# Routing phase: split-precision dispatch matmul, transposed combine weights halved over banks 5 and 7, and the semaphores around them

A Trainium2 kernel in raw Bass, reviewed for correctness before it was run.

## The reference

~~~python
import numpy as np
import jax
import jax.numpy as jnp
def _softmax(x, axis=-1):
    return jax.nn.softmax(x, axis=axis)
def _gelu(x):
    return jax.nn.gelu(x, approximate=True)
def _silu(x):
    return jax.nn.silu(x)
def _sigmoid(x):
    return jax.nn.sigmoid(x)
def _layernorm(x, axis=-1, eps=1e-05):
    m = jnp.mean(x, axis=axis, keepdims=True)
    v = jnp.var(x, axis=axis, keepdims=True)
    return (x - m) / jnp.sqrt(v + eps)
def _scatter_add(tgt, idx, src, axis=0):
    return tgt.at[idx].add(src)
def _segment_sum(src, seg, n):
    return jax.ops.segment_sum(src, seg, n)
kernel_name = 'mk_seq_preln_d1_jaxref_r8_f87ca2'
def setup_inputs(seed: int=0):
    np.random.seed(seed)
    _w = jnp.asarray
    def _L0_attn_setup():
        import jax, jax.numpy as jnp
        import numpy as np
        N_EMBD = 128
        BLOCK_SIZE = 256
        B = 8
        LN_EPS = 1e-05
        def _mlp(x, W1, b1, W2, b2):
            h = jax.nn.gelu(x @ W1 + b1, approximate=False)
            return h @ W2 + b2
        key = jax.random.key(seed)
        ks = jax.random.split(key, 14)
        C = N_EMBD
        std = 0.02
        d = {'x': jax.random.normal(ks[0], (B, BLOCK_SIZE, C), dtype=jnp.float32)}
        names = ['q', 'k', 'v']
        i = 1
        for n in names:
            d[f'W1{n}'] = jax.random.normal(ks[i], (C, C), dtype=jnp.float32) * std
            i += 1
            d[f'b1{n}'] = jnp.zeros((C,), dtype=jnp.float32)
            d[f'W2{n}'] = jax.random.normal(ks[i], (C, C), dtype=jnp.float32) * std
            i += 1
            d[f'b2{n}'] = jnp.zeros((C,), dtype=jnp.float32)
        d['ln_w'] = jnp.ones((C,), dtype=jnp.float32)
        d['ln_b'] = jnp.zeros((C,), dtype=jnp.float32)
        return d
    _L0_attn_in = _L0_attn_setup()
    def _L0_ffn_setup():
        import jax, jax.numpy as jnp
        import numpy as np
        EPS = 1e-12
        def rms_norm(t, gamma):
            n = jnp.maximum(jnp.linalg.norm(t, axis=-1, keepdims=True), EPS)
            scale = jnp.sqrt(jnp.asarray(t.shape[-1], t.dtype))
            return t / n * scale * gamma
        key = jax.random.key(seed)
        ks = jax.random.split(key, 4)
        b, s, d = (4, 512, 128)
        e, t = (8, 64)
        hidden = 4 * d
        return {'x': jax.random.normal(ks[0], (b, s, d), dtype=jnp.float32), 'gamma_x': jnp.ones((d,), dtype=jnp.float32), 'gamma_slot': jnp.ones((d,), dtype=jnp.float32), 'slot_embeds': jax.random.normal(ks[1], (e, t, d), dtype=jnp.float32), 'w1': jax.random.normal(ks[2], (d, hidden), dtype=jnp.float32) * (1.0 / np.sqrt(d)), 'w2': jax.random.normal(ks[3], (hidden, d), dtype=jnp.float32) * (1.0 / np.sqrt(hidden))}
    _L0_ffn_in = _L0_ffn_setup()
    _d = {'L0_attn_x': _L0_attn_in['x'], 'L0_attn_W1q': _L0_attn_in['W1q'], 'L0_attn_b1q': _L0_attn_in['b1q'], 'L0_attn_W2q': _L0_attn_in['W2q'], 'L0_attn_b2q': _L0_attn_in['b2q'], 'L0_attn_W1k': _L0_attn_in['W1k'], 'L0_attn_b1k': _L0_attn_in['b1k'], 'L0_attn_W2k': _L0_attn_in['W2k'], 'L0_attn_b2k': _L0_attn_in['b2k'], 'L0_attn_W1v': _L0_attn_in['W1v'], 'L0_attn_b1v': _L0_attn_in['b1v'], 'L0_attn_W2v': _L0_attn_in['W2v'], 'L0_attn_b2v': _L0_attn_in['b2v'], 'L0_attn_ln_w': _L0_attn_in['ln_w'], 'L0_attn_ln_b': _L0_attn_in['ln_b'], 'L0_ffn_gamma_x': _L0_ffn_in['gamma_x'], 'L0_ffn_gamma_slot': _L0_ffn_in['gamma_slot'], 'L0_ffn_slot_embeds': _L0_ffn_in['slot_embeds'], 'L0_ffn_w1': _L0_ffn_in['w1'], 'L0_ffn_w2': _L0_ffn_in['w2']}
    _x0 = _d['L0_attn_x']
    _d['L0_attn_x'] = jax.random.normal(jax.random.fold_in(jax.random.key(seed), 1), (8, 256, 128), dtype=_x0.dtype)
    del _x0
    return _d
def reference(L0_attn_x, L0_attn_W1q, L0_attn_b1q, L0_attn_W2q, L0_attn_b2q, L0_attn_W1k, L0_attn_b1k, L0_attn_W2k, L0_attn_b2k, L0_attn_W1v, L0_attn_b1v, L0_attn_W2v, L0_attn_b2v, L0_attn_ln_w, L0_attn_ln_b, L0_ffn_gamma_x, L0_ffn_gamma_slot, L0_ffn_slot_embeds, L0_ffn_w1, L0_ffn_w2):
    def _L0_attn_ref(x, W1q, b1q, W2q, b2q, W1k, b1k, W2k, b2k, W1v, b1v, W2v, b2v, ln_w, ln_b):
        import jax, jax.numpy as jnp
        import numpy as np
        N_EMBD = 128
        BLOCK_SIZE = 256
        B = 8
        LN_EPS = 1e-05
        def _mlp(x, W1, b1, W2, b2):
            h = jax.nn.gelu(x @ W1 + b1, approximate=False)
            return h @ W2 + b2
        Bsz, T, C = x.shape
        q = _mlp(x, W1q, b1q, W2q, b2q)
        k = _mlp(x, W1k, b1k, W2k, b2k)
        v = _mlp(x, W1v, b1v, W2v, b2v)
        scale = np.sqrt(N_EMBD * BLOCK_SIZE).astype(np.float32)
        scores = jnp.einsum('bid,bjd->bij', q, k) / scale
        mask = jnp.tril(jnp.ones((T, T), dtype=scores.dtype))
        scores = scores * mask
        out = jnp.einsum('bij,bjd->bid', scores, v)
        mu = jnp.mean(out, axis=-1, keepdims=True)
        var = jnp.mean(jnp.square(out - mu), axis=-1, keepdims=True)
        out = (out - mu) * jax.lax.rsqrt(var + LN_EPS) * ln_w + ln_b
        return out
    def _L0_ffn_ref(x, gamma_x, gamma_slot, slot_embeds, w1, w2):
        import jax, jax.numpy as jnp
        import numpy as np
        EPS = 1e-12
        def rms_norm(t, gamma):
            n = jnp.maximum(jnp.linalg.norm(t, axis=-1, keepdims=True), EPS)
            scale = jnp.sqrt(jnp.asarray(t.shape[-1], t.dtype))
            return t / n * scale * gamma
        b, s, d = x.shape
        e, t, _ = slot_embeds.shape
        xn = rms_norm(x, gamma_x)
        se = rms_norm(slot_embeds, gamma_slot)
        logits = jnp.einsum('bsd,etd->bset', xn, se)
        dispatch = jax.nn.softmax(logits, axis=1)
        slots = jnp.einsum('bsd,bset->betd', xn, dispatch)
        h = jax.nn.gelu(slots @ w1, approximate=False)
        processed = h @ w2
        combine = jax.nn.softmax(logits.reshape(b, s, e * t), axis=-1)
        out = jnp.einsum('bnd,bsn->bsd', processed.reshape(b, e * t, d), combine)
        return out
    x = L0_attn_x
    x = x + _L0_attn_ref(_layernorm(x, axis=-1), L0_attn_W1q, L0_attn_b1q, L0_attn_W2q, L0_attn_b2q, L0_attn_W1k, L0_attn_b1k, L0_attn_W2k, L0_attn_b2k, L0_attn_W1v, L0_attn_b1v, L0_attn_W2v, L0_attn_b2v, L0_attn_ln_w, L0_attn_ln_b)
    x = x + _L0_ffn_ref(_layernorm(x, axis=-1), L0_ffn_gamma_x, L0_ffn_gamma_slot, L0_ffn_slot_embeds, L0_ffn_w1, L0_ffn_w2)
    return x
_drawn_inputs = setup_inputs
def setup_inputs(seed=0):
    import zlib
    import numpy as np
    out = dict(_drawn_inputs(seed))
    spreads = {'L0_attn_b1q': (0.0, 0.1),
     'L0_attn_b2q': (0.0, 0.1),
     'L0_attn_b1k': (0.0, 0.1),
     'L0_attn_b2k': (0.0, 0.1),
     'L0_attn_b1v': (0.0, 0.1),
     'L0_attn_b2v': (0.0, 0.1),
     'L0_attn_ln_w': (1.0, 0.2),
     'L0_attn_ln_b': (0.0, 0.1),
     'L0_ffn_gamma_x': (1.0, 0.2),
     'L0_ffn_gamma_slot': (1.0, 0.2)}
    factors = {}
    for name, (base, spread) in spreads.items():
        noise = np.random.default_rng([zlib.crc32(name.encode()), seed]).standard_normal(out[name].shape)
        drawn = base * np.exp(spread * noise) if base else spread * noise
        out[name] = jnp.asarray(drawn.astype(out[name].dtype))
    for name, factor in factors.items():
        out[name] = (out[name] * factor).astype(out[name].dtype)
    return out
~~~

## The kernel before

This version passed the check below.

Parts that the change does not touch are left out, as marked.

~~~python
from contextlib import ExitStack
import concourse.bass as bass
from concourse import mybir
F32 = mybir.dt.float32
F32R = mybir.dt.float32r
ALU = mybir.AluOpType
ACT = mybir.ActivationFunctionType
AX = mybir.AxisListType
LN_EPS = 1e-5
RMS_EPS = 1e-12
HI, LO = 0, 1
ATTN, ROUTE, EXPERT = range(3)
def build(nc, x, W1q, b1q, W2q, b2q, W1k, b1k, W2k, b2k, W1v, b1v, W2v, b2v, ln_w, ln_b,
          gamma_x, gamma_slot, slot_embeds, w1, w2, out):
    B, T, C = x.shape
    P = 128
    NT = T // P
    E = slot_embeds.shape[0] * slot_embeds.shape[1]
    NE = E // P
    HID = w1.shape[1]
    NH = HID // P
    NG = 2
    GH = NH // NG
    assert C == P and NT == 2 and NE == 4 and NH == 4
    inv_scale = 1.0 / float((C * T) ** 0.5)
    SW = T + P
    X_GROUPS = [(0, 1), (1, 3), (3, 5), (5, B)]
# ... lines 28 to 30 left out
    with ctx:
        def sb(name, shape, dt=F32):
            return ctx.enter_context(nc.sbuf_tensor(name, [P] + list(shape), dt))
        def sem(name):
            return ctx.enter_context(nc.semaphore(name))
# ... lines 36 to 68 left out
        xT_s = sb("xT_s", [2, T], F32R)
        hidT = sb("hidT", [3, T])
        qkT = sb("qkT", [2, T])
        v_sb = sb("v_sb", [NT, C])
# ... lines 73 to 86 left out
        z_cur = sb("z_cur", [NT, C])
        x1_all = sb("x1_all", [B, NT, C])
        z_all = sb("z_all", [B, NT, C])
        zT_all = sb("zT_all", [B, 2, T], F32R)
        slots_all = sb("slots_all", [B, 2, E], F32R)
        CT_all = sb("CT_all", [B, NE, T])
        ZC_all = sb("ZC_all", [B, NT])
        rZC_all = sb("rZC_all", [B, NT])
        z_st = sb("z_st", [NT, C])
        zT_st = sb("zT_st", [2, T], F32R)
        nmC = sb("nmC", [NT])
        nmD = sb("nmD", [NE])
        ZD = sb("ZD", [NE])
        rZD = sb("rZD", [NE])
        Cx = sb("Cx", [NT, E])
        Dx = sb("Dx", [NE, T])
        Dn = sb("Dn", [NE, T])
        D_sb = sb("D_sb", [NT, E])
        CT_st = sb("CT_st", [NE, T])
        h_f = sb("h_f", [NG, GH, E])
        h_hi = sb("h_hi", [NG, GH, E], F32R)
        h_lo = sb("h_lo", [NG, GH, E], F32R)
        PT_sb = sb("PT_sb", [E])
        P_sb = sb("P_sb", [NE, C])
        out_sb = sb("out_sb", [NT, C])
        ps = ctx.enter_context(nc.psum_tensor("ps", [P, 8, 512], F32))
        xT_ps = ps[:, 0, 0:T]
        hqk_ps = ps[:, 1, :].rearrange("p (m t) -> p m t", m=2)
        hv_ps = ps[:, 2, 0:T]
        qk_ps = ps[:, 3, :].rearrange("p (m t) -> p m t", m=2)
        v_ps = ps[:, 4, 0:NT * C].rearrange("p (t c) -> p t c", t=NT)
        s_ps = ps[:, 5, 0:SW]
        a_ps = ps[:, 6, 0:NT * C].rearrange("p (t c) -> p t c", t=NT)
        zT_ps = ps[:, 7, 0:T]
        slotT_ps = ps[:, 0, :]
        L_ps = ps[:, 1:3, :]
        LT_ps = ps[:, 3:5, :].rearrange("p k (e t) -> p (k e) t", e=2)
        D_ps = ps[:, 5:7, :]
        CT_ps = ps[:, 5:7, :].rearrange("p k (e t) -> p (k e) t", e=2)
        slots_ps = ps[:, 0, :]
        h_ps = [ps[:, 3:5, :], ps[:, 1:3, :]]
        PT_ps = ps[:, 7, :]
        P_ps = ps[:, 5, :].rearrange("p (e c) -> p e c", e=NE)
        out_ps = ps[:, 6, 0:NT * C].rearrange("p (t c) -> p t c", t=NT)
        ld_x = [sem(f"ld_x{g}") for g in range(len(X_GROUPS))]
        ld_W1, ld_W2, ld_b1, ld_b2, ld_rows, ld_slot, ld_w = (
            sem("ld_W1"), sem("ld_W2"), sem("ld_b1"), sem("ld_b2"), sem("ld_rows"), sem("ld_slot"),
            sem("ld_w"))
        ident_set, mask_set, half_set, gelu_warmed = (
            sem("ident_set"), sem("mask_set"), sem("half_set"), sem("gelu_warmed"))
        W1_split, w_hi, w_lo, gg_set = sem("W1_split"), sem("w_hi"), sem("w_lo"), sem("gg_set")
        slot_sq_done, slot_ms_set, slot_r_set, slot_n_set = (
            sem("slot_sq_done"), sem("slot_ms_set"), sem("slot_r_set"), sem("slot_n_set"))
        slot_turned, slotT_hi, slotT_lo = sem("slot_turned"), sem("slotT_hi"), sem("slotT_lo")
        x_stats, x_moments, x_eps, x_rstd, x_nb_set = (
            sem("x_stats"), sem("x_moments"), sem("x_eps"), sem("x_rstd"), sem("x_nb_set"))
        xn_ready, x_turned, xT_hi, xT_lo = sem("xn_ready"), sem("x_turned"), sem("xT_hi"), sem("xT_lo")
        hid_mm, hid_ready = sem("hid_mm"), sem("hid_ready")
        qk_mm, qk_ready, v_mm, v_ready = sem("qk_mm"), sem("qk_ready"), sem("v_mm"), sem("v_ready")
        s_mm, s_ready, a_mm = sem("s_mm"), sem("s_ready"), sem("a_mm")
        a_stats, a_moments, a_eps, a_rstd, ac_ready = (
            sem("a_stats"), sem("a_moments"), sem("a_eps"), sem("a_rstd"), sem("ac_ready"))
        xb_ready, x1_ready = sem("xb_ready"), sem("x1_ready")
        z_stats, z_moments, z_u_set, z_w_set, z_rstd, z_ready = (
            sem("z_stats"), sem("z_moments"), sem("z_u_set"), sem("z_w_set"), sem("z_rstd"), sem("z_ready"))
        x1_saved, z_saved = sem("x1_saved"), sem("z_saved")
        z_turned, zT_hi, zT_lo = sem("z_turned"), sem("zT_hi"), sem("zT_lo")
        z_staged, zT_staged = sem("z_staged"), sem("zT_staged")
        LT_mm, L_mm, D_max, C_max = sem("LT_mm"), sem("L_mm"), sem("D_max"), sem("C_max")
        D_exp, C_exp, ZD_inv, ZC_inv, Dn_ready = (
            sem("D_exp"), sem("C_exp"), sem("ZD_inv"), sem("ZC_inv"), sem("Dn_ready"))
        D_turned, D_ready, C_turned, CT_ready = sem("D_turned"), sem("D_ready"), sem("C_turned"), sem("CT_ready")
        slots_mm, slots_hi, slots_lo = sem("slots_mm"), sem("slots_hi"), sem("slots_lo")
        CT_staged = sem("CT_staged")
        h_mm, h_ready, h_hi_ready, h_lo_ready, PT_mm = (
            sem("h_mm"), sem("h_ready"), sem("h_hi_ready"), sem("h_lo_ready"), sem("PT_mm"))
        PT_ready, P_turned, P_ready, out_mm, out_ready = (
            sem("PT_ready"), sem("P_turned"), sem("P_ready"), sem("out_mm"), sem("out_ready"))
        out_stored = sem("out_stored")
        block = ctx.enter_context(nc.Block())
        SCHEDULE = [(ATTN, -1, 4), (ATTN, 4, B - 1), (ATTN, B - 1, B + 1), (ROUTE, -1, 0), (ATTN, B + 1, B + 2),
                    (ROUTE, 0, 1), (ATTN, B + 2, B + 3), (ROUTE, 1, 2), (ROUTE, 2, B - 2),
                    (ROUTE, B - 2, B), (EXPERT, -1, 2), (EXPERT, 2, B - 1), (EXPERT, B - 1, B + 1)]
        LOOPS = [(ATTN, 4, B - 1), (ROUTE, 2, B - 2), (EXPERT, 2, B - 1)]
        def run(eng, phases, before):
            for part in SCHEDULE:
                phase, k0, k1 = part
                stages = phases[phase]
                if part in LOOPS:
                    before.get((phase, k0), lambda: None)()
                    if not stages:
                        continue
                    offsets = [o for o, _ in stages]
                    with eng.Fori(k0, k1) as k:
                        at = {o: in_register(eng, k + o, k0 + o, k1 - 1 + o) for o in range(min(offsets), max(offsets) + 2)}
                        for o, stage in stages:
                            stage(at[o], at[o + 1])
                else:
                    for k in range(k0, k1):
                        before.get((phase, k), lambda: None)()
                        for o, stage in stages:
                            if 0 <= k + o < B:
                                stage(k + o, k + o + 1)
        def in_register(eng, value, least, most):
            return eng.snap(eng.to_reg(value), min_val=least, max_val=most)
        def last_batch(b):
            return isinstance(b, int) and b == B - 1
        def freed(eng, semaphore, count):
            if not (isinstance(count, int) and count <= 0):
                eng.wait_ge(semaphore, count)
        def own_instruction(eng):
            eng.wait_ge(half_set, 1)
        @block.sync
        def _(sp):
# ... lines 201 to 214 left out
            def save_x1(b, n):
                own_instruction(sp)
                sp.wait_ge(x1_ready, n)
                sp.dma_start(x1_all[:, b], x1_cur[:, :, :]).then_inc(x1_saved, 16)
            def save_z(b, n):
                own_instruction(sp)
                sp.wait_ge(z_ready, n)
                sp.dma_start(z_all[:, b], z_cur[:, :, :]).then_inc(z_saved, 16)
            def stage_zT(b, n):
                own_instruction(sp)
                sp.wait_ge(zT_hi, n)
                sp.wait_ge(zT_lo, n)
                freed(sp, L_mm, b)
                sp.dma_start(zT_st[:, :, :].bitcast(F32), zT_all[:, b].bitcast(F32)).then_inc(zT_staged, 16)
            def stage_z(b, n):
                landed = 16 * n if isinstance(n, int) else in_register(sp, 16 * n, 16, 16 * B)
                own_instruction(sp)
                sp.wait_ge(z_saved, landed)
                freed(sp, slots_mm, b)
                sp.dma_start(z_st[:, :, :], z_all[:, b]).then_inc(z_staged, 16)
            def stage_CT(b, n):
                if last_batch(b):
                    return
                own_instruction(sp)
                sp.wait_ge(CT_ready, n)
                freed(sp, out_mm, b)
                sp.dma_start(CT_st[:, :, :], CT_all[:, b]).then_inc(CT_staged, 16)
            def store(b, n):
                own_instruction(sp)
                sp.wait_ge(out_ready, n)
                sp.dma_start(out_v[:, b], out_sb[:, :, :]).then_inc(out_stored, 16)
            run(sp, [[(-2, save_x1), (-2, save_z)], [(0, stage_z), (2, stage_zT)], [(0, stage_CT), (-1, store)]],
                {(ATTN, B - 1): lambda: stage_zT(0, 1)})
            sp.wait_ge(out_stored, 16 * B)
        @block.gpsimd
        def _(pool):
            nc.gpsimd.memset(minus_half[:, :], -0.5).then_inc(half_set, 1)
            nc.gpsimd.memset(ident[:, :], 0.0).then_inc(ident_set, 1)
            nc.gpsimd.memset(mask[:, :], inv_scale).then_inc(mask_set, 1)
            pool.wait_ge(ident_set, 1)
            nc.gpsimd.affine_select(out=ident[:, :], in_=ident[:, :], compare_op=ALU.not_equal, fill=1.0,
                                    base=0, pattern=[[-1, P]], channel_multiplier=1).then_inc(ident_set, 1)
            for row, b in ((b2v_row, b2v), (lnw_row, ln_w)):
                pool.dma_start(row[:, :], b.partition_broadcast(P)).then_inc(ld_rows, 16)
            def load_slots():
                pool.dma_start(slot_raw[:, :, :],
                               slot_embeds.rearrange("e t c -> (e t) c").rearrange("(k p) c -> p k c", p=P)
                               ).then_inc(ld_slot, 16)
                pool.dma_start(gx_col[:, :], gamma_x[:, None]).then_inc(ld_slot, 16)
                pool.dma_start(gs_col[:, :], gamma_slot[:, None]).then_inc(ld_slot, 16)
            def mask_triangles():
                pool.wait_ge(mask_set, 1)
                for c0 in (0, T):
                    tri = mask[:, c0:c0 + P]
                    nc.gpsimd.affine_select(out=tri, in_=tri, compare_op=ALU.is_ge, fill=0.0, base=0,
                                            pattern=[[1, P]], channel_multiplier=-1).then_inc(mask_set, 1)
            def x_rsqrt(g):
                b0, b1 = X_GROUPS[g]
                cols = slice(b0 * NT, b1 * NT)
                pool.wait_ge(half_set, 1)
                pool.wait_ge(x_moments, g + 1)
                nc.gpsimd.tensor_scalar(x_ve[:, cols], x_mv[:, b0:b1, :, 1].rearrange("p b t -> p (b t)"),
                                        LN_EPS, 1.0, ALU.add, ALU.mult).then_inc(x_eps, 1)
                pool.wait_ge(x_eps, g + 1)
                nc.gpsimd.tensor_tensor(x_rs[:, cols], x_ve[:, cols], minus_half[:, 0:(b1 - b0) * NT], ALU.pow
                                        ).then_inc(x_rstd, 1)
            def slot_rsqrt():
                pool.wait_ge(slot_ms_set, 1)
                nc.gpsimd.tensor_tensor(slot_r[:, :], slot_ms[:, :], minus_half[:, 0:NE], ALU.pow
                                        ).then_inc(slot_r_set, 1)
            def experts_rest(i, w_s, w_raw):
                pool.wait_ge(w_hi, i + 1)
                nc.gpsimd.tensor_tensor(w_s[:, LO], w_raw, w_s[:, HI].bitcast(F32), ALU.subtract).then_inc(w_lo, 1)
            def x_plus_bias(b, n):
                freed(pool, x1_ready, b)
                nc.gpsimd.tensor_tensor(xb[:, :, :], x_sb[:, b],
                                        lnb_row[:, :].unsqueeze(1).to_broadcast([P, NT, C]), ALU.add
                                        ).then_inc(xb_ready, 1)
            def a_rsqrt(b, n):
                own_instruction(pool)
                pool.wait_ge(a_moments, n)
                nc.gpsimd.tensor_scalar(a_ve[:, :], a_mv[:, :, 1], LN_EPS, 1.0, ALU.add, ALU.mult
                                        ).then_inc(a_eps, 1)
                pool.wait_ge(a_eps, n)
                freed(pool, x1_ready, b)
                nc.gpsimd.tensor_tensor(a_rs[:, :], a_ve[:, :], minus_half[:, 0:NT], ALU.pow).then_inc(a_rstd, 1)
            def z_rsqrt(b, n):
                pool.wait_ge(z_w_set, n)
                nc.gpsimd.tensor_tensor(z_rs[:, :], z_w[:, :], minus_half[:, 0:NT], ALU.pow).then_inc(z_rstd, 1)
            def z_normalise(b, n):
                landed = 16 * b if isinstance(b, int) else in_register(pool, 16 * b, 16, 16 * B)
                own_instruction(pool)
                pool.wait_ge(z_rstd, n)
                freed(pool, z_turned, b)
                freed(pool, z_saved, landed)
                for t in range(NT):
                    last = nc.gpsimd.tensor_scalar(z_cur[:, t], x1_cur[:, t], z_nm[:, t:t + 1], z_rs[:, t:t + 1],
                                                   ALU.add, ALU.mult)
                last.then_inc(z_ready, 1)
            def D_normalise(b, n):
                own_instruction(pool)
                pool.wait_ge(ZD_inv, n)
                freed(pool, D_turned, b)
                for e in range(NE):
                    last = nc.gpsimd.tensor_scalar(Dn[:, e], Dx[:, e], rZD[:, e:e + 1], 1.0, ALU.mult, ALU.mult)
                last.then_inc(Dn_ready, 1)
            def before_start():
                x_rsqrt(0)
                pool.dma_start(lnb_row[:, :], ln_b.partition_broadcast(P)).then_inc(ld_rows, 16)
            def before_0():
                x_rsqrt(1)
                mask_triangles()
            def before_1():
                pool.wait_ge(ld_rows, 48)
                load_slots()
                x_rsqrt(2)
            def before_2():
                experts_rest(0, w1_s, w1_raw[:, :])
            def before_3():
                x_rsqrt(3)
                slot_rsqrt()
            run(pool, [[(-1, x_plus_bias), (-2, z_rsqrt), (-2, z_normalise), (-1, a_rsqrt)],
                       [(1, D_normalise)], []],
                {(ATTN, -1): before_start, (ATTN, 0): before_0, (ATTN, 1): before_1, (ATTN, 2): before_2,
                 (ATTN, 3): before_3, (ATTN, B - 1): lambda: experts_rest(1, w2_s, w2_raw[:, :, :])})
        @block.scalar
        def _(act):
            act.wait_ge(half_set, 1)
            nc.scalar.activation(gelu_warm[:, :], minus_half[:, 0:1], ACT.Gelu).then_inc(gelu_warmed, 1)
            def x_group(g):
                act.wait_ge(ld_x[g], 16)
                act.wait_ge(x_rstd, g + 1)
# ... lines 347 to 354 left out
            def hidden_qk(b, n):
                freed(act, v_mm, b)
                act.wait_ge(hid_mm, 2 * b + 1)
                for m in range(2):
                    nc.scalar.activation(hidT[:, m], hqk_ps[:, m], ACT.Gelu, bias=b1_col[:, m:m + 1]
                                         ).then_inc(hid_ready, 1)
            def hidden_v(b, n):
                act.wait_ge(hid_mm, 2 * b + 2)
                nc.scalar.activation(hidT[:, 2], hv_ps, ACT.Gelu, bias=b1_col[:, 2:3]).then_inc(hid_ready, 1)
            def xT_round(b, n):
                act.wait_ge(x_turned, n)
                freed(act, hid_mm, 2 * b)
                nc.scalar.copy(xT_s[:, HI], xT_ps).then_inc(xT_hi, 1)
            def qk(b, n):
                act.wait_ge(qk_mm, n)
# ... lines 370 to 373 left out
            def zT_round(b, n):
                act.wait_ge(z_turned, n)
                nc.scalar.copy(zT_all[:, b, HI], zT_ps).then_inc(zT_hi, 1)
            def round_experts():
                act.wait_ge(ld_w, 32)
                nc.scalar.copy(w1_s[:, HI], w1_raw[:, :]).then_inc(w_hi, 1)
                nc.scalar.copy(w2_s[:, HI], w2_raw[:, :, :]).then_inc(w_hi, 1)
            def slot_squares():
                act.wait_ge(ld_slot, 48)
                for e in range(NE):
                    nc.scalar.activation(slot_sq[:, e], slot_raw[:, e], ACT.Square,
                                         accum_out=slot_ss[:, e:e + 1]).then_inc(slot_sq_done, 1)
            def slot_round():
                act.wait_ge(slot_turned, 1)
                act.wait_ge(gg_set, 1)
                nc.scalar.activation(slotT_s[:, HI], slotT_ps, ACT.Identity, scale=gg_col[:, 0:1]
                                     ).then_inc(slotT_hi, 1)
            def D_back(b, n):
                act.wait_ge(D_turned, n)
                freed(act, slots_mm, b)
                nc.scalar.copy(D_sb[:, :, :], D_ps).then_inc(D_ready, 1)
            def exp_D(b, n):
                act.wait_ge(D_max, n)
                freed(act, Dn_ready, b)
                freed(act, ZD_inv, b)
                for e in range(NE):
                    last = nc.scalar.activation(Dx[:, e], LT_ps[:, e], ACT.Exp, bias=nmD[:, e:e + 1],
                                                accum_out=ZD[:, e:e + 1])
                last.then_inc(D_exp, 1)
            def slots_round(b, n):
                act.wait_ge(slots_mm, n)
                nc.scalar.activation(slots_all[:, b, HI], slots_ps, ACT.Identity, scale=gx_col[:, 0:1]
                                     ).then_inc(slots_hi, 1)
            def exp_C(b, n):
                act.wait_ge(C_max, n)
                freed(act, C_turned, b)
                for t in range(NT):
                    last = nc.scalar.activation(Cx[:, t], L_ps[:, t], ACT.Exp, bias=nmC[:, t:t + 1],
                                                accum_out=ZC_all[:, b, t:t + 1])
                last.then_inc(C_exp, 1)
            def gelu_group(g):
                def stage(b, n):
                    act.wait_ge(h_mm, NG * b + g + 1)
                    freed(act, h_lo_ready, NG * b + g - 1)
                    nc.scalar.activation(h_f[:, g], h_ps[g], ACT.Gelu).then_inc(h_ready, 1)
                    act.wait_ge(h_ready, NG * b + g + 1)
                    freed(act, PT_mm, NG * b + g - 1)
                    nc.scalar.copy(h_hi[:, g], h_f[:, g]).then_inc(h_hi_ready, 1)
                return stage
            def P_copy(b, n):
                act.wait_ge(P_turned, n)
                freed(act, out_mm, b)
                nc.scalar.copy(P_sb[:, :, :], P_ps).then_inc(P_ready, 1)
            def before_0():
                x_group(1)
                act.wait_ge(ld_b1, 48)
                act.wait_ge(ld_b2, 32)
            def before_2():
                slot_squares()
                x_group(2)
            run(act, [[(1, x_normalise), (0, hidden_qk), (0, hidden_v), (-3, zT_round), (1, xT_round), (0, qk)],
                      [(0, D_back), (1, exp_D), (0, slots_round), (1, exp_C)],
                      [(1, gelu_group(0)), (1, gelu_group(1)), (0, P_copy)]],
                {(ATTN, -1): lambda: x_group(0), (ATTN, 0): before_0, (ATTN, 1): round_experts, (ATTN, 2): before_2,
                 (ATTN, 4): lambda: x_group(3), (ATTN, B - 1): slot_round})
        @block.vector
        def _(dve):
            def x_moments_of(g):
                b0, b1 = X_GROUPS[g]
                dve.wait_ge(ld_x[g], 16)
                for b in range(b0, b1):
# ... lines 445 to 460 left out
            def split_W1():
                dve.wait_ge(ld_W1, 48)
                nc.vector.tensor_copy(W1_s[:, :, HI], W1_raw[:, :, :]).then_inc(W1_split, 1)
                dve.wait_ge(W1_split, 1)
                nc.vector.tensor_tensor(W1_s[:, :, LO], W1_raw[:, :, :], W1_s[:, :, HI].bitcast(F32),
                                        ALU.subtract).then_inc(W1_split, 1)
            def slot_mean_square():
                dve.wait_ge(slot_sq_done, NE)
                nc.vector.tensor_scalar(slot_ms[:, :], slot_ss[:, :], 1.0 / C, RMS_EPS ** 2 / C,
                                        ALU.mult, ALU.max).then_inc(slot_ms_set, 1)
# ... lines 471 to 543 left out
            def zT_rest(b, n):
                dve.wait_ge(zT_hi, n)
                nc.vector.tensor_tensor(zT_all[:, b, LO], zT_ps, zT_all[:, b, HI].bitcast(F32), ALU.subtract
                                        ).then_inc(zT_lo, 1)
            def max_D(b, n):
                dve.wait_ge(LT_mm, n)
                freed(dve, D_exp, b)
                nc.vector.tensor_reduce(nmD[:, :], LT_ps, AX.X, ALU.max, negate=True).then_inc(D_max, 1)
            def max_C(b, n):
                dve.wait_ge(L_mm, n)
                freed(dve, C_exp, b)
                nc.vector.tensor_reduce(nmC[:, :], L_ps, AX.X, ALU.max, negate=True).then_inc(C_max, 1)
            def invert_ZD(b, n):
                dve.wait_ge(D_exp, n)
                freed(dve, Dn_ready, b)
                nc.vector.reciprocal(rZD[:, :], ZD[:, :]).then_inc(ZD_inv, 1)
            def CT_copy(b, n):
                dve.wait_ge(C_turned, n)
                nc.vector.tensor_copy(CT_all[:, b], CT_ps).then_inc(CT_ready, 1)
                nc.vector.reciprocal(rZC_all[:, b], ZC_all[:, b]).then_inc(ZC_inv, 1)
            def slots_rest(b, n):
                dve.wait_ge(slots_hi, n)
                nc.vector.scalar_tensor_tensor(out=slots_all[:, b, LO], in0=slots_ps, scalar=gx_col[:, 0:1],
                                               in1=slots_all[:, b, HI].bitcast(F32), op0=ALU.mult,
                                               op1=ALU.subtract).then_inc(slots_lo, 1)
            def h_rest(g):
                def stage(b, n):
                    dve.wait_ge(h_hi_ready, NG * b + g + 1)
                    freed(dve, PT_mm, NG * b + g - 1)
                    nc.vector.tensor_tensor(h_lo[:, g], h_f[:, g], h_hi[:, g].bitcast(F32), ALU.subtract
                                            ).then_inc(h_lo_ready, 1)
                return stage
# ... lines 576 to 595 left out
                x_bias(1)
                x_moments_of(2)
                dve.wait_ge(ld_rows, 48)
            def before_2():
                x_bias(2)
                x_moments_of(3)
                slot_mean_square()
            run(dve, [[(-1, mask_scores), (-2, residual), (-2, z_sums), (-2, z_variance), (-1, a_sums), (-3, zT_rest),
                       (1, xT_rest), (-1, a_centre), (0, v_bias)],
                      [(1, max_D), (1, max_C), (1, invert_ZD), (0, CT_copy), (0, slots_rest)],
                      [(1, h_rest(0)), (0, PT_copy), (1, h_rest(1)), (-1, finish)]],
                {(ATTN, -1): before_start, (ATTN, 0): before_0,
                 (ATTN, 1): lambda: dve.wait_ge(mask_set, 3), (ATTN, 2): before_2,
                 (ATTN, 3): lambda: x_bias(3), (ATTN, 4): slot_normalise,
                 (ATTN, B - 1): slot_rest})
        @block.tensor
        def _(pe):
            def three_pass(dst, stationary, moving, start, stop):
                nc.tensor.matmul(dst, stationary(HI), moving(HI), start=start, stop=False)
                nc.tensor.matmul(dst, stationary(HI), moving(LO), start=False, stop=False)
                return nc.tensor.matmul(dst, stationary(LO), moving(HI), start=False, stop=stop)
            def turn_x(b, n):
                pe.wait_ge(xn_ready, n)
                freed(pe, xT_hi, b)
                freed(pe, xT_lo, b)
                for t in range(NT):
                    last = nc.tensor.transpose(xT_ps[:, t * P:(t + 1) * P], xn[:, t], ident[:, :])
                last.then_inc(x_turned, 1)
            def hidden(b, n):
# ... lines 625 to 627 left out
                for m in range(3):
                    dst = hqk_ps[:, m] if m < 2 else hv_ps
                    last = three_pass(dst, lambda s: W1_s[:, m, s], lambda s: xT_s[:, s], True, True)
                    if m:
                        last.then_inc(hid_mm, 1)
# ... lines 633 to 652 left out
            def attend(b, n):
# ... lines 654 to 657 left out
                nc.tensor.matmul(a_ps[:, 1], sT[:, P:T], v_sb[:, 0], start=True, stop=False)
                nc.tensor.matmul(a_ps[:, 1], sT[:, T:SW], v_sb[:, 1], start=False, stop=True).then_inc(a_mm, 1)
            def turn_z(b, n):
                pe.wait_ge(z_ready, n)
                freed(pe, zT_hi, b)
                freed(pe, zT_lo, b)
                for t in range(NT):
                    last = nc.tensor.transpose(zT_ps[:, t * P:(t + 1) * P], z_cur[:, t], ident[:, :])
                last.then_inc(z_turned, 1)
            def turn_slots():
                pe.wait_ge(slot_n_set, 1)
                pe.wait_ge(xT_hi, B)
                pe.wait_ge(xT_lo, B)
                for e in range(NE):
                    last = nc.tensor.transpose(slotT_ps[:, e * P:(e + 1) * P], slot_n[:, e], ident[:, :])
                last.then_inc(slot_turned, 1)
            def logits_T(b, n):
                pe.wait_ge(zT_hi, n)
                pe.wait_ge(zT_lo, n)
                freed(pe, D_exp, b)
                for e in range(NE):
                    last = three_pass(LT_ps[:, e], lambda s: slotT_s[:, s, e * P:(e + 1) * P],
                                      lambda s: zT_all[:, b, s], True, True)
                last.then_inc(LT_mm, 1)
            def logits(b, n):
                pe.wait_ge(zT_staged, 16 * n)
                freed(pe, C_exp, b)
                for t in range(NT):
                    last = three_pass(L_ps[:, t], lambda s: zT_st[:, s, t * P:(t + 1) * P],
                                      lambda s: slotT_s[:, s], True, True)
                last.then_inc(L_mm, 1)
            def turn_D(b, n):
                pe.wait_ge(Dn_ready, n)
                freed(pe, CT_ready, b)
                for t in range(NT):
                    for e in range(NE):
                        last = nc.tensor.transpose(D_ps[:, t, e * P:(e + 1) * P], Dn[:, e, t * P:(t + 1) * P],
                                                   ident[:, :])
                last.then_inc(D_turned, 1)
            def turn_C(b, n):
                pe.wait_ge(C_exp, n)
                pe.wait_ge(D_ready, n)
                for e in range(NE):
                    for t in range(NT):
                        last = nc.tensor.transpose(CT_ps[:, e, t * P:(t + 1) * P], Cx[:, t, e * P:(e + 1) * P],
                                                   ident[:, :])
                last.then_inc(C_turned, 1)
            def slots(b, n):
                pe.wait_ge(D_ready, n)
                pe.wait_ge(z_staged, 16 * n)
                freed(pe, slots_lo, b)
                for t in range(NT):
                    last = nc.tensor.matmul(slots_ps, z_st[:, t], D_sb[:, t], start=(t == 0), stop=(t == NT - 1))
                last.then_inc(slots_mm, 1)
            def expert_hidden(g):
                def stage(b, n):
                    pe.wait_ge(slots_hi, n)
                    pe.wait_ge(slots_lo, n)
                    freed(pe, h_ready, NG * b + g - 1)
                    for j in range(GH):
                        m = g * GH + j
                        last = three_pass(h_ps[g][:, j], lambda s: w1_s[:, s, m * P:(m + 1) * P],
                                          lambda s: slots_all[:, b, s], True, True)
                    last.then_inc(h_mm, 1)
                return stage
            def expert_out(g):
                def stage(b, n):
# ... lines 725 to 728 left out
                    for j in range(GH):
                        m = g * GH + j
                        last = three_pass(PT_ps, lambda s: w2_s[:, s, m],
                                          lambda s: (h_hi, h_lo)[s][:, g, j], m == 0, m == NH - 1)
                    last.then_inc(PT_mm, 1)
                return stage
            def turn_P(b, n):
                pe.wait_ge(PT_ready, n)
                freed(pe, P_ready, b)
                for e in range(NE):
                    last = nc.tensor.transpose(P_ps[:, e], PT_sb[:, e * P:(e + 1) * P], ident[:, :])
                last.then_inc(P_turned, 1)
            def combine(b, n):
                pe.wait_ge(P_ready, n)
                CT = CT_st
                if last_batch(b):
                    CT = CT_all[:, b]
                else:
                    pe.wait_ge(CT_staged, 16 * n)
                freed(pe, out_ready, b)
                for t in range(NT):
                    for e in range(NE):
                        last = nc.tensor.matmul(out_ps[:, t], CT[:, e, t * P:(t + 1) * P], P_sb[:, e],
                                                start=(e == 0), stop=(e == NE - 1))
                last.then_inc(out_mm, 1)
            def weights_in():
                pe.wait_ge(W1_split, 2)
            def attention_left_1_to_4():
                pe.wait_ge(slotT_lo, 1)
                pe.wait_ge(hid_ready, 3 * B)
                pe.wait_ge(qk_ready, 2 * B)
                pe.wait_ge(v_ready, B)
            def attention_left_the_rest():
                pe.wait_ge(s_ready, B)
                pe.wait_ge(ac_ready, B)
            def routing_left_1_to_4():
                pe.wait_ge(C_exp, B)
                pe.wait_ge(D_exp, B)
                pe.wait_ge(w_lo, 2)
            def routing_left_the_rest():
                pe.wait_ge(CT_ready, B)
                pe.wait_ge(zT_lo, B)
            run(pe, [[(-1, scores), (0, hidden), (-3, turn_z), (-1, attend), (1, turn_x), (0, project)],
                     [(1, logits_T), (0, turn_D), (1, logits), (0, slots), (0, turn_C)],
                     [(1, expert_hidden(0)), (0, expert_out(0)), (1, expert_hidden(1)), (0, expert_out(1)),
                      (-1, combine), (0, turn_P)]],
                {(ATTN, -1): lambda: pe.wait_ge(ident_set, 2), (ATTN, 0): weights_in,
                 (ATTN, B - 1): turn_slots, (ROUTE, -1): attention_left_1_to_4,
                 (ROUTE, 0): attention_left_the_rest, (EXPERT, -1): routing_left_1_to_4,
                 (EXPERT, 0): routing_left_the_rest})
_INS = ['L0_attn_x', 'L0_attn_W1q', 'L0_attn_b1q', 'L0_attn_W2q', 'L0_attn_b2q', 'L0_attn_W1k', 'L0_attn_b1k',
        'L0_attn_W2k', 'L0_attn_b2k', 'L0_attn_W1v', 'L0_attn_b1v', 'L0_attn_W2v', 'L0_attn_b2v', 'L0_attn_ln_w',
        'L0_attn_ln_b', 'L0_ffn_gamma_x', 'L0_ffn_gamma_slot', 'L0_ffn_slot_embeds', 'L0_ffn_w1', 'L0_ffn_w2']
_OUTS = [((8, 256, 128), 'float32')]
def kernel(**inputs):
    import numpy as _np
    import concourse.bacc as _bacc
# ... lines 786 to 789 left out
    for name in _INS:
        a = _np.ascontiguousarray(inputs[name])
        arrays[f"in_{name}_dram"] = a
        args.append(nc.dram_tensor(f"in_{name}_dram", a.shape, _mybir.dt.from_np(a.dtype), kind="ExternalInput").ap())
    for i, (shape, dtype) in enumerate(_OUTS):
        dt = _mybir.dt.from_np(_np.dtype(dtype))
        args.append(nc.dram_tensor(f"out_{i}_dram", shape, dt, kind="ExternalOutput").ap())
# ... lines 797 to 801 left out
~~~

## The change

The slot dispatch matmul moves from plain fp32 operands to three float32r passes. The staged z and the turned dispatch weights are each split into a rounded part and a remainder (`z_s`, `D_s`). The transposed combine weights go through PSUM as two half-batches, in banks 5 and 7, so that evacuating one half overlaps turning the other and bank 6 is free earlier. `P_sb` moves into the dead `hidT` space to pay for the new SBUF buffers.

~~~diff
--- before.py
+++ after.py
@@ -92,23 +92,24 @@
         CT_all = sb("CT_all", [B, NE, T])
         ZC_all = sb("ZC_all", [B, NT])
         rZC_all = sb("rZC_all", [B, NT])
         z_st = sb("z_st", [NT, C])
+        z_s = sb("z_s", [2, NT, C], F32R)
         zT_st = sb("zT_st", [2, T], F32R)
         nmC = sb("nmC", [NT])
         nmD = sb("nmD", [NE])
         ZD = sb("ZD", [NE])
         rZD = sb("rZD", [NE])
         Cx = sb("Cx", [NT, E])
         Dx = sb("Dx", [NE, T])
         Dn = sb("Dn", [NE, T])
-        D_sb = sb("D_sb", [NT, E])
+        D_s = sb("D_s", [2, NT, E], F32R)
         CT_st = sb("CT_st", [NE, T])
         h_f = sb("h_f", [NG, GH, E])
         h_hi = sb("h_hi", [NG, GH, E], F32R)
         h_lo = sb("h_lo", [NG, GH, E], F32R)
         PT_sb = sb("PT_sb", [E])
-        P_sb = sb("P_sb", [NE, C])
+        P_sb = hidT[:, 0:2, :].rearrange("p m (e c) -> p (m e) c", e=2)
         out_sb = sb("out_sb", [NT, C])
         ps = ctx.enter_context(nc.psum_tensor("ps", [P, 8, 512], F32))
         xT_ps = ps[:, 0, 0:T]
         hqk_ps = ps[:, 1, :].rearrange("p (m t) -> p m t", m=2)
@@ -121,9 +122,9 @@
         slotT_ps = ps[:, 0, :]
         L_ps = ps[:, 1:3, :]
         LT_ps = ps[:, 3:5, :].rearrange("p k (e t) -> p (k e) t", e=2)
         D_ps = ps[:, 5:7, :]
-        CT_ps = ps[:, 5:7, :].rearrange("p k (e t) -> p (k e) t", e=2)
+        CT_ps = [ps[:, k, :].rearrange("p (e t) -> p e t", e=2) for k in (5, 7)]
         slots_ps = ps[:, 0, :]
         h_ps = [ps[:, 3:5, :], ps[:, 1:3, :]]
         PT_ps = ps[:, 7, :]
         P_ps = ps[:, 5, :].rearrange("p (e c) -> p e c", e=NE)
@@ -154,9 +155,10 @@
         z_staged, zT_staged = sem("z_staged"), sem("zT_staged")
         LT_mm, L_mm, D_max, C_max = sem("LT_mm"), sem("L_mm"), sem("D_max"), sem("C_max")
         D_exp, C_exp, ZD_inv, ZC_inv, Dn_ready = (
             sem("D_exp"), sem("C_exp"), sem("ZD_inv"), sem("ZC_inv"), sem("Dn_ready"))
-        D_turned, D_ready, C_turned, CT_ready = sem("D_turned"), sem("D_ready"), sem("C_turned"), sem("CT_ready")
+        D_turned, D_hi, D_lo, z_hi, z_lo = sem("D_turned"), sem("D_hi"), sem("D_lo"), sem("z_hi"), sem("z_lo")
+        C_turned, CT_ready = sem("C_turned"), sem("CT_ready")
         slots_mm, slots_hi, slots_lo = sem("slots_mm"), sem("slots_hi"), sem("slots_lo")
         CT_staged = sem("CT_staged")
         h_mm, h_ready, h_hi_ready, h_lo_ready, PT_mm = (
             sem("h_mm"), sem("h_ready"), sem("h_hi_ready"), sem("h_lo_ready"), sem("PT_mm"))
@@ -229,15 +231,16 @@
             def stage_z(b, n):
                 landed = 16 * n if isinstance(n, int) else in_register(sp, 16 * n, 16, 16 * B)
                 own_instruction(sp)
                 sp.wait_ge(z_saved, landed)
-                freed(sp, slots_mm, b)
+                freed(sp, z_lo, b)
                 sp.dma_start(z_st[:, :, :], z_all[:, b]).then_inc(z_staged, 16)
             def stage_CT(b, n):
                 if last_batch(b):
                     return
+                both_halves = 2 * n if isinstance(n, int) else in_register(sp, 2 * n, 2, 2 * B)
                 own_instruction(sp)
-                sp.wait_ge(CT_ready, n)
+                sp.wait_ge(CT_ready, both_halves)
                 freed(sp, out_mm, b)
                 sp.dma_start(CT_st[:, :, :], CT_all[:, b]).then_inc(CT_staged, 16)
             def store(b, n):
                 own_instruction(sp)
@@ -310,8 +313,17 @@
                 for t in range(NT):
                     last = nc.gpsimd.tensor_scalar(z_cur[:, t], x1_cur[:, t], z_nm[:, t:t + 1], z_rs[:, t:t + 1],
                                                    ALU.add, ALU.mult)
                 last.then_inc(z_ready, 1)
+            def split_z(b, n):
+                landed = 16 * n if isinstance(n, int) else in_register(pool, 16 * n, 16, 16 * B)
+                own_instruction(pool)
+                pool.wait_ge(z_staged, landed)
+                freed(pool, slots_mm, b)
+                nc.gpsimd.tensor_copy(z_s[:, HI], z_st[:, :, :]).then_inc(z_hi, 1)
+                pool.wait_ge(z_hi, n)
+                nc.gpsimd.tensor_tensor(z_s[:, LO], z_st[:, :, :], z_s[:, HI].bitcast(F32), ALU.subtract
+                                        ).then_inc(z_lo, 1)
             def D_normalise(b, n):
                 own_instruction(pool)
                 pool.wait_ge(ZD_inv, n)
                 freed(pool, D_turned, b)
@@ -333,9 +345,9 @@
             def before_3():
                 x_rsqrt(3)
                 slot_rsqrt()
             run(pool, [[(-1, x_plus_bias), (-2, z_rsqrt), (-2, z_normalise), (-1, a_rsqrt)],
-                       [(1, D_normalise)], []],
+                       [(0, split_z), (1, D_normalise)], []],
                 {(ATTN, -1): before_start, (ATTN, 0): before_0, (ATTN, 1): before_1, (ATTN, 2): before_2,
                  (ATTN, 3): before_3, (ATTN, B - 1): lambda: experts_rest(1, w2_s, w2_raw[:, :, :])})
         @block.scalar
         def _(act):
@@ -387,12 +399,12 @@
                 act.wait_ge(slot_turned, 1)
                 act.wait_ge(gg_set, 1)
                 nc.scalar.activation(slotT_s[:, HI], slotT_ps, ACT.Identity, scale=gg_col[:, 0:1]
                                      ).then_inc(slotT_hi, 1)
-            def D_back(b, n):
+            def D_round(b, n):
                 act.wait_ge(D_turned, n)
                 freed(act, slots_mm, b)
-                nc.scalar.copy(D_sb[:, :, :], D_ps).then_inc(D_ready, 1)
+                nc.scalar.copy(D_s[:, HI], D_ps).then_inc(D_hi, 1)
             def exp_D(b, n):
                 act.wait_ge(D_max, n)
                 freed(act, Dn_ready, b)
                 freed(act, ZD_inv, b)
@@ -422,18 +434,18 @@
                 return stage
             def P_copy(b, n):
                 act.wait_ge(P_turned, n)
                 freed(act, out_mm, b)
-                nc.scalar.copy(P_sb[:, :, :], P_ps).then_inc(P_ready, 1)
+                nc.scalar.copy(P_sb, P_ps).then_inc(P_ready, 1)
             def before_0():
                 x_group(1)
                 act.wait_ge(ld_b1, 48)
                 act.wait_ge(ld_b2, 32)
             def before_2():
                 slot_squares()
                 x_group(2)
             run(act, [[(1, x_normalise), (0, hidden_qk), (0, hidden_v), (-3, zT_round), (1, xT_round), (0, qk)],
-                      [(0, D_back), (1, exp_D), (0, slots_round), (1, exp_C)],
+                      [(0, D_round), (1, exp_D), (0, slots_round), (1, exp_C)],
                       [(1, gelu_group(0)), (1, gelu_group(1)), (0, P_copy)]],
                 {(ATTN, -1): lambda: x_group(0), (ATTN, 0): before_0, (ATTN, 1): round_experts, (ATTN, 2): before_2,
                  (ATTN, 4): lambda: x_group(3), (ATTN, B - 1): slot_round})
         @block.vector
@@ -557,11 +569,16 @@
                 dve.wait_ge(D_exp, n)
                 freed(dve, Dn_ready, b)
                 nc.vector.reciprocal(rZD[:, :], ZD[:, :]).then_inc(ZD_inv, 1)
             def CT_copy(b, n):
-                dve.wait_ge(C_turned, n)
-                nc.vector.tensor_copy(CT_all[:, b], CT_ps).then_inc(CT_ready, 1)
+                for h in range(2):
+                    dve.wait_ge(C_turned, 2 * b + h + 1)
+                    nc.vector.tensor_copy(CT_all[:, b, 2 * h:2 * h + 2], CT_ps[h]).then_inc(CT_ready, 1)
                 nc.vector.reciprocal(rZC_all[:, b], ZC_all[:, b]).then_inc(ZC_inv, 1)
+            def D_rest(b, n):
+                dve.wait_ge(D_hi, n)
+                freed(dve, slots_mm, b)
+                nc.vector.tensor_tensor(D_s[:, LO], D_ps, D_s[:, HI].bitcast(F32), ALU.subtract).then_inc(D_lo, 1)
             def slots_rest(b, n):
                 dve.wait_ge(slots_hi, n)
                 nc.vector.scalar_tensor_tensor(out=slots_all[:, b, LO], in0=slots_ps, scalar=gx_col[:, 0:1],
                                                in1=slots_all[:, b, HI].bitcast(F32), op0=ALU.mult,
@@ -601,9 +618,9 @@
                 x_moments_of(3)
                 slot_mean_square()
             run(dve, [[(-1, mask_scores), (-2, residual), (-2, z_sums), (-2, z_variance), (-1, a_sums), (-3, zT_rest),
                        (1, xT_rest), (-1, a_centre), (0, v_bias)],
-                      [(1, max_D), (1, max_C), (1, invert_ZD), (0, CT_copy), (0, slots_rest)],
+                      [(1, max_D), (0, D_rest), (1, max_C), (1, invert_ZD), (0, CT_copy), (0, slots_rest)],
                       [(1, h_rest(0)), (0, PT_copy), (1, h_rest(1)), (-1, finish)]],
                 {(ATTN, -1): before_start, (ATTN, 0): before_0,
                  (ATTN, 1): lambda: dve.wait_ge(mask_set, 3), (ATTN, 2): before_2,
                  (ATTN, 3): lambda: x_bias(3), (ATTN, 4): slot_normalise,
@@ -687,28 +704,37 @@
                                       lambda s: slotT_s[:, s], True, True)
                 last.then_inc(L_mm, 1)
             def turn_D(b, n):
                 pe.wait_ge(Dn_ready, n)
-                freed(pe, CT_ready, b)
+                freed(pe, D_lo, b)
+                freed(pe, CT_ready, 2 * b - 1)
                 for t in range(NT):
                     for e in range(NE):
                         last = nc.tensor.transpose(D_ps[:, t, e * P:(e + 1) * P], Dn[:, e, t * P:(t + 1) * P],
                                                    ident[:, :])
                 last.then_inc(D_turned, 1)
             def turn_C(b, n):
                 pe.wait_ge(C_exp, n)
-                pe.wait_ge(D_ready, n)
-                for e in range(NE):
+                for h in range(2):
+                    if h == 0:
+                        pe.wait_ge(D_lo, n)
+                    else:
+                        freed(pe, CT_ready, 2 * b)
+                    for e in range(2 * h, 2 * h + 2):
+                        for t in range(NT):
+                            last = nc.tensor.transpose(CT_ps[h][:, e - 2 * h, t * P:(t + 1) * P],
+                                                       Cx[:, t, e * P:(e + 1) * P], ident[:, :])
+                    last.then_inc(C_turned, 1)
+            def slots(b, n):
+                pe.wait_ge(D_hi, n)
+                pe.wait_ge(z_lo, n)
+                freed(pe, slots_lo, b)
+                for s, d in ((HI, HI), (LO, HI), (HI, LO)):
+                    if d == LO:
+                        pe.wait_ge(D_lo, n)
                     for t in range(NT):
-                        last = nc.tensor.transpose(CT_ps[:, e, t * P:(t + 1) * P], Cx[:, t, e * P:(e + 1) * P],
-                                                   ident[:, :])
-                last.then_inc(C_turned, 1)
-            def slots(b, n):
-                pe.wait_ge(D_ready, n)
-                pe.wait_ge(z_staged, 16 * n)
-                freed(pe, slots_lo, b)
-                for t in range(NT):
-                    last = nc.tensor.matmul(slots_ps, z_st[:, t], D_sb[:, t], start=(t == 0), stop=(t == NT - 1))
+                        last = nc.tensor.matmul(slots_ps, z_s[:, s, t], D_s[:, d, t],
+                                                start=((s, d, t) == (HI, HI, 0)), stop=((d, t) == (LO, NT - 1)))
                 last.then_inc(slots_mm, 1)
             def expert_hidden(g):
                 def stage(b, n):
                     pe.wait_ge(slots_hi, n)
@@ -760,20 +786,23 @@
                 pe.wait_ge(v_ready, B)
             def attention_left_the_rest():
                 pe.wait_ge(s_ready, B)
                 pe.wait_ge(ac_ready, B)
+                pe.wait_ge(zT_lo, B - 1)
             def routing_left_1_to_4():
                 pe.wait_ge(C_exp, B)
                 pe.wait_ge(D_exp, B)
                 pe.wait_ge(w_lo, 2)
             def routing_left_the_rest():
-                pe.wait_ge(CT_ready, B)
-                pe.wait_ge(zT_lo, B)
+                pe.wait_ge(D_lo, B)
+                pe.wait_ge(CT_ready, 2 * B)
             run(pe, [[(-1, scores), (0, hidden), (-3, turn_z), (-1, attend), (1, turn_x), (0, project)],
                      [(1, logits_T), (0, turn_D), (1, logits), (0, slots), (0, turn_C)],
                      [(1, expert_hidden(0)), (0, expert_out(0)), (1, expert_hidden(1)), (0, expert_out(1)),
                       (-1, combine), (0, turn_P)]],
                 {(ATTN, -1): lambda: pe.wait_ge(ident_set, 2), (ATTN, 0): weights_in,
+                 (ATTN, B + 2): lambda: pe.wait_ge(CT_ready, 2),
+                 (ROUTE, 1): lambda: pe.wait_ge(zT_lo, B),
                  (ATTN, B - 1): turn_slots, (ROUTE, -1): attention_left_1_to_4,
                  (ROUTE, 0): attention_left_the_rest, (EXPERT, -1): routing_left_1_to_4,
                  (EXPERT, 0): routing_left_the_rest})
 _INS = ['L0_attn_x', 'L0_attn_W1q', 'L0_attn_b1q', 'L0_attn_W2q', 'L0_attn_b2q', 'L0_attn_W1k', 'L0_attn_b1k',
~~~

## The check

The check is the build for the chip, then a run in the instruction-level simulator with its race detector on. The run must end, and the outputs must be finite and agree with the reference within bounds. The ways it can end:

A. it passes
B. a data race: two accesses to the same memory (SBUF, PSUM or DRAM) that nothing orders, a PSUM bank conflict among them
C. a semaphore race: a wait that different increments can meet, or an increment or clear that is not ordered with a wait and can change what the wait sees
D. deadlock or hang: instructions wait on each other for ever, whether the build finds the cycle, the simulator stops, or the run times out
E. NaN or inf turns up in an output or on the way
F. wrong values: finite, but they differ from the reference by more than the check allows
G. a read of memory that was never written or still holds another tile's data, or an access out of bounds
H. the build refuses the kernel: no space, an operand or instruction that the hardware rules do not allow, or a check of the builder such as low-precision accumulation
I. the chip stops the program with an error

## The review, before the run

**Counts.** `CT_ready` and `C_turned` now rise twice per batch, and `D_ready` becomes `D_hi`/`D_lo`. Every wait on them has to follow.

- `CT_copy` waits `2 * b + h + 1` on `C_turned`. Right.
- `stage_CT` waits `2 * n` on `CT_ready`, and `routing_left_the_rest` waits `2 * B`. Right.
- `turn_D` frees bank 5 with `CT_ready >= 2 * b - 1`, the first half of batch b-1. Right.
- `turn_C` frees bank 7 with `CT_ready >= 2 * b`. Right.
- `exp_C` is not in the diff and still says `freed(act, C_turned, b)`. This is the place that deserves the least trust.

**Cx.** ACT writes it in `exp_C(b)`; PE reads it in `turn_C(b-1)`. `C_turned` reaches 2b only when batch b-1 is fully turned, so the wait has to be `2 * b`.

- For b=1 the wait is 1. The h=0 transposes of batch 0 satisfy it while h=1 still reads `Cx[:, t, 256:512]`.
- For b=2 the wait is 2, already met by batch 0, so nothing holds `exp_C(2)` behind `turn_C(1)`.
- For b=3 the wait is 3 where 6 is needed, and the gap keeps growing.

Other edges could still order the pair, so each was followed.

- In trip k=b-1, ACT runs `D_round(b-1)`, `exp_D(b)`, `slots_round(b-1)`, `exp_C(b)`.
- `slots_round` waits `slots_mm`, and PE issues `slots` before `turn_C`.
- `exp_C(b)` waits `C_max`. `max_C(b)` needs `L_mm` from `logits(b)`, also before `turn_C(b-1)` on PE, and DVE runs `max_C(b)` before `CT_copy(b-1)`.
- The `exp_D` waits (`D_max`, `Dn_ready`, `ZD_inv`) do not pass through `turn_C(b-1)` either.

Nothing orders the write of `Cx` after the earlier read. The engines run independently and meet only at semaphores, so a race detector should report ACT writing against PE reading. Left to run, a batch could also transpose its successor's exponentials.

**Other buffers, found ordered.**
- `D_ps`, banks 5 and 6: `D_round` then `D_rest` (waits `D_hi`). `turn_C` h=0 waits `D_lo >= n`; the next `turn_D` waits `D_lo >= b`.
- `D_s`: both writers wait `slots_mm >= b`. `slots` waits `D_hi`, then `D_lo` before the LO pass.
- `z_st`: `stage_z` waits `z_lo >= b`, the last Pool read.
- `z_s`: `split_z` waits `slots_mm >= b`, and the subtraction waits its own `z_hi`.
- Bank 7 shared with `zT_ps`: `zT_lo >= B - 1` before ROUTE 0, `CT_ready >= 2` before `turn_z(7)`, `zT_lo >= B` before ROUTE 1. Each hook key falls on an unrolled trip, so each fires.
- `P_sb` over `hidT`: the attention reads are on PE, well before `P_turned`, on which `P_copy` waits. Two rows of 256 fold cleanly to `[4, 128]`.
- `slots_ps`: start on the first of six matmuls, stop on the last, one group in bank 0.

**Deadlock.** In ROUTE 0, PE `slots(0)` needs `D_lo(0)`. DVE issues that after `max_D(1)`, whose `LT_mm` comes from the earlier `logits_T(1)`. `split_z(0)` needs only `stage_z(0)`. `CT_copy(0)` precedes `zT_rest(7)` on DVE, matching PE's `CT_ready >= 2` hook. No cycle found. The stale wait is too weak, so it cannot hang.

**Space, dtypes and numerics.** SBUF grows by 4 KiB net per partition: +2 `z_s`, +4 for `D_s`, −2 `P_sb`. The visible buffers sum to about 161 KiB. The hidden ones look like about 46 KiB more, close to the roughly 208 KiB usable that the Trainium skill's "SBUF — State Buffer" page gives, so a small build risk remains. Float32r operands are written by rounding instructions, as in the code that already passed. Three-pass accuracy matches the other matmuls.

Chances: A 4%, B 87%, C 2%, D 1%, E 0.5%, F 2%, G 0.5%, H 3%, I 0%.
Forecast: B

## The result

The version failed with a data race.

~~~text
RaceCondition: Single-core race (core 0)
WRITE(Cx) without proper synchronization with prior op READ(Cx) which is PE instruction #233, but this WRITE is only synchronized with PE instructions through #232.
Prior Instruction I-1885 :  PE Matmult out=[dt.float32@ps_set+3584:[[4096, 128], [1, 128]]] in=[dt.float32@ident_set:[[128, 128], [1, 128]], dt.float32@Cx_set+256:[[1024, 128], [1, 128]]] start_tensor_calc=True stop_tensor_calc=True is_transpose=True tile_size=(128, 128) tile_position=(0, 0) 
Current Instruction I-732 : ACT Activation wait:S[C_turned]>=1 out=[dt.float32@Cx_set:[[1024, 128], [1, 512]], dt.float32@ZC_all_set+2:[[16, 128], [1, 1]]] in=[dt.float32@ps_set+512:[[4096, 128], [1, 512]], dt.float32@nmC_set:[[2, 128], [1, 1]], 1, 0] func=ActivationFunctionType.Exp 
~~~

## The repair

A later version passed the same check. Against the failing version:

~~~diff
--- before.py
+++ after.py
@@ -412,19 +412,19 @@
                     last = nc.scalar.activation(Dx[:, e], LT_ps[:, e], ACT.Exp, bias=nmD[:, e:e + 1],
                                                 accum_out=ZD[:, e:e + 1])
                 last.then_inc(D_exp, 1)
             def slots_round(b, n):
                 act.wait_ge(slots_mm, n)
                 nc.scalar.activation(slots_all[:, b, HI], slots_ps, ACT.Identity, scale=gx_col[:, 0:1]
                                      ).then_inc(slots_hi, 1)
             def exp_C(b, n):
                 act.wait_ge(C_max, n)
-                freed(act, C_turned, b)
+                freed(act, C_turned, 2 * b)
                 for t in range(NT):
                     last = nc.scalar.activation(Cx[:, t], L_ps[:, t], ACT.Exp, bias=nmC[:, t:t + 1],
                                                 accum_out=ZC_all[:, b, t:t + 1])
                 last.then_inc(C_exp, 1)
             def gelu_group(g):
                 def stage(b, n):
                     act.wait_ge(h_mm, NG * b + g + 1)
                     freed(act, h_lo_ready, NG * b + g - 1)
                     nc.scalar.activation(h_f[:, g], h_ps[g], ACT.Gelu).then_inc(h_ready, 1)
~~~

## Why

**The fault.** The change splits the turn of the combine weights into two halves. In `turn_C`, `last.then_inc(C_turned, 1)` now sits inside `for h in range(2):`, so `C_turned` rises by two per batch instead of one. `CT_copy`, the reader that takes the data out of PSUM, was rescaled to `dve.wait_ge(C_turned, 2 * b + h + 1)`. `exp_C`, which reuses `Cx`, was left with `freed(act, C_turned, b)`. That count means "batch b-1 is turned" only under the old scale. Under the new one it has to be `2 * b`.

**Reading the message.** The offsets are in fp32 elements.

- The current instruction reads `ps_set+512`, which is the start of bank 1, so t = 0 of `L_ps`. It writes its sum to `ZC_all_set+2`. `ZC_all` is `[B, NT]` with NT = 2, so offset 2 is batch 1, t = 0. This is the first activation of `exp_C(1)`, and it carries `S[C_turned]>=1`, which is `b`.
- The prior instruction writes `ps_set+3584`, and 3584 = 7 × 512, so it is at the start of bank 7. It reads `Cx_set+256`, so t = 0, e = 2. This is the first transpose of the h = 1 half.
- The batch of that read is 0. `turn_C(1)` waits for `C_exp` to reach 2, which `exp_C(1)` itself provides, so only `turn_C(0)` can come before this write.

**The order of events.** In trip k = 0 of ROUTE, PE issues `logits_T(1)`, `turn_D(0)`, `logits(1)`, `slots(0)`, `turn_C(0)`. The last transpose of h = 0 raises `C_turned` to 1. For b = 0, `freed(pe, CT_ready, 2 * b)` emits no wait, so the first h = 1 transpose comes directly after. That fits the message: the write is ordered behind PE instruction #232, and the read is #233.

ACT's other waits in that trip reach back only to earlier PE work. `C_max` comes from `max_C(1)`, which needs `logits(1)`. `slots_mm` comes from `slots(0)`. Both precede `turn_C(0)` on PE. The activation writes 512 columns, which include the columns from 256 on that h = 1 reads.

Later batches would be looser still. For b = 2 the wait is 2, which batch 0 alone satisfies, so nothing would hold `exp_C(2)` behind either half of `turn_C(1)`. The printed report names only the pair above; how the later trips would have gone is not shown.

**The repair.** It is one line: `freed(act, C_turned, 2 * b)`. The count 2b is reached only when the last transpose of the second half of batch b-1 has completed, so every read of `Cx` for the batches before b precedes the write. This restores the missing order; it does not merely quiet the check.

It closes no cycle. `turn_C(b-1)` needs `exp_C(b-1)`, `D_rest(b-1)` and the copies of batch b-2. None of these depends on `exp_C(b)`, and the repaired version passed.

**What has nothing to do with it.** The repair leaves `z_s`, `D_s`, `D_hi`/`D_lo`, the `P_sb` overlay on `hidT`, the bank 7 hooks and the rescaled `CT_ready` waits as they were. The rest of the printed repair is context.

**Not settled.** No output of the failing version is shown. Whether its values would have been wrong in the simulator without the detector is not run.

## On a chip

The fault would also be dangerous on a chip: the Trainium skill's page "Trainium Architecture — The Big Picture" says the engines run in parallel and synchronize only through semaphores, and by the code no semaphore holds `exp_C(b)` behind all of `turn_C(b-1)`. If ACT got ahead, PE would transpose some of the next batch's exponentials into `CT_ps` for the earlier batch and `CT_copy` would carry them into `CT_all`, giving finite wrong combine weights that nothing in the code would report. Whether the timing would actually let ACT overtake is not run.

## The review in hindsight

The review was right, in letter and in line. The deciding step was to list every printed wait on the two semaphores whose rate changed, including those outside the diff: "`exp_C` is not in the diff and still says `freed(act, C_turned, b)`."

It then put numbers in: for b=1 "The h=0 transposes of batch 0 satisfy it while h=1 still reads `Cx[:, t, 256:512]`". That is the pair the tool printed, a wait of 1 against a read at `Cx_set+256`.

It also did not stop at the stale count. It followed `slots_mm`, `C_max` and the `exp_D` waits back to PE and found that each ends before `turn_C(b-1)`, so no other edge covered for the weak wait. That left a pass unlikely. The remark that a too-weak wait cannot hang separated the race from a deadlock. No real flaw shows against the result.

## What to carry to other kernels

When a change makes a semaphore rise more often per trip, search the whole kernel for every wait on it, including lines the diff does not show. Waits that free a buffer for reuse are as much affected as waits for data. Put small trip numbers into each wait: a stale count is then too weak, so it does not hang but leaves accesses unordered: a write over data still being read where the wait frees a buffer, a read that may come too early where it waits for data. Before calling it a race, follow the engine's other waits to see whether one already covers the reader.
